# A change to a kernel

A Trainium2 kernel in Tile. Each change is traced through the code before it is run; then its result is given, and at the end why.

## The inputs

The reference program's inputs, by name, type and shape:

~~~text
x: float32 [16, 128, 256]
ctx_512: float32 [16, 128, 128]
itok_BxS2xS_0_7: int32 [16, 128, 128]
L0_attn_W_Q: float32 [16, 256, 64]
L0_attn_b_Q: float32 [16, 64]
L0_attn_W_K: float32 [16, 256, 64]
L0_attn_b_K: float32 [16, 64]
L0_attn_W_V: float32 [16, 256, 64]
L0_attn_b_V: float32 [16, 64]
L0_attn_W_O: float32 [16, 64, 256]
L0_attn_b_O: float32 [256]
L0_xattn_proj_in: float32 [8, 512, 256]
L0_xattn_proj_out: float32 [8, 256, 512]
L0_ffn_router_w: float32 [256, 16]
L0_ffn_wg_r: float32 [16, 256, 64]
L0_ffn_wu_r: float32 [16, 256, 64]
L0_ffn_wd_r: float32 [16, 64, 256]
L0_ffn_wg_s: float32 [2, 256, 128]
L0_ffn_wu_s: float32 [2, 256, 128]
L0_ffn_wd_s: float32 [2, 128, 256]
L1_attn_Wqkv: float32 [256, 768]
L1_attn_Wproj: float32 [256, 256]
L1_attn_bproj: float32 [256]
L1_xattn_Wq: float32 [256, 256]
L1_xattn_bq: float32 [256]
L1_xattn_Wk: float32 [128, 256]
L1_xattn_bk: float32 [256]
L1_xattn_Wv: float32 [128, 256]
L1_xattn_bv: float32 [256]
L1_xattn_Wo: float32 [256, 256]
L1_xattn_bo: float32 [256]
L1_ffn_gate_w: float32 [8, 256]
L1_ffn_gate_b: float32 [8]
L1_ffn_rms_w: float32 [8]
L1_ffn_w1: float32 [8, 256, 512]
L1_ffn_b1: float32 [8, 512]
L1_ffn_w2: float32 [8, 512, 256]
L1_ffn_b2: float32 [8, 256]
~~~

## The kernel

This version passes the check below. Parts that the changes do not touch are left out, as marked.

~~~python
from contextlib import ExitStack, nullcontext
import concourse.bass as bass
import concourse.tile as tile
from concourse import mybir
from concourse.masks import make_identity
from concourse._compat import with_exitstack
F32 = mybir.dt.float32
I32 = mybir.dt.int32
AF = mybir.ActivationFunctionType
ALU = mybir.AluOpType
AX = mybir.AxisListType
P = 128
D = 256
KC = D // P
NB = 16
GB = 4
HB = 2 * GB
TILES = 32
NG = NB // GB
T = GB * P
NH = 16
EPS = 1e-5
EPS_RMS = 2.0 ** -23
@with_exitstack
def kernel_body(ctx: ExitStack, tc: tile.TileContext, a: dict, out: bass.AP):
    nc = tc.nc
    cp = ctx.enter_context(tc.tile_pool(name="const", bufs=1))
    wp = ctx.enter_context(tc.tile_pool(name="dense", bufs=2))
    ap = ctx.enter_context(tc.tile_pool(name="attn", bufs=3))
    xp = ctx.enter_context(tc.tile_pool(name="acts", bufs=NG))
    p2 = ctx.enter_context(tc.tile_pool(name="p2", bufs=2))
    p3 = ctx.enter_context(tc.tile_pool(name="p3", bufs=3))
    p4 = ctx.enter_context(tc.tile_pool(name="p4", bufs=4))
    dp = ctx.enter_context(tc.tile_pool(name="dram", bufs=NG, space=bass.MemoryType.DRAM))
    sp = ctx.enter_context(tc.tile_pool(name="small", bufs=4))
    ps = ctx.enter_context(tc.tile_pool(name="psum", bufs=2, space=bass.MemoryType.PSUM))
    def bank(tag):
        return ps.tile([P, T], F32, tag=tag, name=f"ps{tag}")
    recent = [None]
    def mm(*args, **how):
        recent[0] = nc.tensor.matmul(*args, **how)
        return recent[0]
    def transpose(out_, in_):
        n = in_.shape[0]
        return nc.tensor.transpose(out_, in_, ident[:n, :n])
    def joined(first):
        return nullcontext() if first else tc.high_priority()
    def together(first, *steps):
        for step in steps:
            tc.add_manual_dep(
                first.ins, step.ins.name,
                mybir.DependencyInfo(mybir.DependencyClass.Sync, mybir.DependencyReason.DATA),
                reason="together",
            )
    def load_x(g):
        x = xp.tile([P, GB, D], F32, tag="x", name="x")
        nc.sync.dma_start(
            out=x, in_=a["x"][g * GB:(g + 1) * GB].rearrange("b p d -> p b d")
        )
        return x
    def load_w(tag, size, name, *parts, bufs=None, later=False):
        w = (ap if tag == "attn" else wp).tile([P, size], F32, tag=tag, name=name, bufs=bufs)
        views, at = [], 0
        for part in parts:
            p_, r, c = part.shape
            v = w[:, at:at + r * c].rearrange("p (r c) -> p r c", r=r)
            step = nc.sync.dma_start(out=v, in_=part)
            if later:
                together(step, recent[0])
            views.append(v)
            at += r * c
        return views
    def load_up(name, *parts):
        return load_w("up", 1024, name, *parts, bufs=3)
    def load_down(name, *parts):
        return load_w("down", 14 * P, name, *parts)
    def load_quad(j):
        cols = slice(j * D, (j + 1) * D)
        return load_w(
            "attn", 2048, f"wquad{j}", a["L0_attn_W_Q"][:, :, cols], a["L0_attn_W_K"][:, :, cols],
            a["L0_attn_W_V"][:, :, cols], a["L0_attn_W_O"][:, 2 * j:2 * j + 2, :],
        )
    def load_shared():
        return load_up("wgs", a["L0_ffn_wg_s"], a["L0_ffn_wu_s"]) + load_down(
            "wds", a["L0_ffn_wd_s"]
        )
    xs = [load_x(0)] + [None] * (NG - 1)
    first_quads = [load_quad(j) for j in range(2)]
    ident = cp.tile([P, P], F32, tag="ident", name="ident")
    make_identity(nc, ident)
    ones = cp.tile([P, P], F32, tag="ones", name="ones")
    nc.gpsimd.memset(ones, 1.0)
    pw = bank("M")
    for _ in range(9):
        mm(pw[:, :P], lhsT=ones, rhs=ones, start=True, stop=True)
    mhalf = cp.tile([P, GB], F32, tag="mhalf", name="mhalf")
    nc.gpsimd.memset(mhalf, -0.5)
    def keep_where(t, pattern, base, mult, fill):
        nc.gpsimd.affine_select(
            out=t, in_=t, pattern=pattern, compare_op=ALU.is_ge,
            fill=fill, base=base, channel_multiplier=mult,
        )
    def mask(name, fill, width):
        t = cp.tile([P, P], F32, tag=name, name=name)
        nc.gpsimd.memset(t, 3.0e38)
        if width is None:
            keep_where(t, [[-1, P]], 0, 1, fill)
        else:
            keep_where(t, [[-1, P]], width, 1, fill)
            keep_where(t, [[1, P]], width, -1, fill)
        return t
    causal = mask("causal", -100000.0, None)
    band = mask("band", -1000000000.0, 8)
    hm = cp.tile([P, 8], F32, tag="hm", name="hm")
    hm4 = cp.tile([P, 4], F32, tag="hm4", name="hm4")
    even = cp.tile([P, 2], F32, tag="even", name="even")
    nc.gpsimd.memset(hm, 1.0)
    keep_where(hm, [[-16, 8]], 0, 1, 0.0)
    keep_where(hm, [[16, 8]], 15, -1, 0.0)
    nc.vector.tensor_tensor(hm4, hm[:, 0:4], hm[:, 4:8], ALU.add)
    nc.vector.tensor_reduce(even, hm.rearrange("p (r k) -> p k r", k=2), AX.X, ALU.add)
    order = cp.tile([P, GB, 16], F32, tag="order", name="order")
    nc.gpsimd.iota(
        order, pattern=[[0, GB], [1, 16]], base=-16, channel_multiplier=0,
        allow_small_or_imprecise_dtypes=True,
    )
    before = cp.tile([P, P], F32, tag="before", name="before")
    nc.gpsimd.memset(before, 1.0)
    keep_where(before, [[1, P]], -1, -1, 0.0)
    def count(name, shape, pattern, rows=0):
        t = cp.tile(shape, F32, tag=name, name=name)
        nc.gpsimd.iota(
            t, pattern=pattern, base=0, channel_multiplier=rows,
            allow_small_or_imprecise_dtypes=True,
        )
        return t
    full = count("full", [P, 16, HB], [[0, 16], [P, HB]])
    numbers = count("numbers", [P, TILES], [[1, TILES]])
    def const(name, shape, src):
        t = cp.tile(shape, F32, tag=name, name=name)
        nc.gpsimd.dma_start(out=t, in_=src)
        return t
    def spread(name):
        n = a[name].shape[1]
        return const("b_" + name, [P, n], a[name].to_broadcast([P, n]))
# ... lines 146 to 160 left out
    UNTIL = "until"
    class Stream:
        def __init__(self, gen):
            self.gen, self.at, self.can, self.share, self.over = gen, 0.0, None, 0.0, False
    class Weaver:
        def __init__(self):
            self.now = 0.0
            self.short = []
        def piece(self, t):
# ... lines 170 to 177 left out
            elif isinstance(got, tuple):
                t.at = got[1]
            else:
                self.now += got
                return got
            return 0.0
        def weave(self, main, side=None, us=(1.0, 1.0), last=False):
            main.share = 0.0
            if side is not None:
                side.share = 0.0
            while not main.over or (last and self.short):
                mains = [t for t in (main, side) if t is not None and not t.over]
                free = [t for t in self.short + mains if t.can is None or t.can()]
                assert free, "nothing can go on"
                ready = [t for t in free if t.at <= self.now]
                if ready:
                    t = min(ready, key=lambda t: (t in mains, t.share))
                else:
                    t = min(free, key=lambda t: t.at)
                t.share += self.piece(t) / us[t is side]
                if t.over and t in self.short:
                    self.short.remove(t)
    weaver = Weaver()
    def transposed(x, xT=None):
        if xT is None:
            xT = xp.tile([P, KC, T], F32, tag="xT", name="xT")
        for c in range(KC):
            pt = bank("H")
            for b in range(GB):
                transpose(pt[:, b * P:(b + 1) * P], x[:, b, c * P:(c + 1) * P])
            if c == 0:
                nc.vector.tensor_copy(xT[:, c, :], pt)
            else:
                last = nc.scalar.copy(xT[:, c, :], pt)
        return xT, last
    class Norm:
        def __init__(self, x):
            self.x = x
            self.mv = sp.tile([P, GB, 2], F32, tag="mv", name="mv")
        def bias(self, row):
            nc.gpsimd.tensor_tensor(
                self.x, self.x, row.unsqueeze(1).to_broadcast([P, GB, D]), ALU.add
            )
        def add(self, b, y, scale=None, last=True, later=False):
            r = self.x[:, b, :]
            if scale is None:
                step = nc.vector.tensor_tensor(r, y, r, ALU.add)
            else:
                step = nc.vector.scalar_tensor_tensor(
                    out=r, in0=y, scalar=scale, in1=r, op0=ALU.mult, op1=ALU.add
# ... lines 228 to 230 left out
            if last:
                st = sp.tile([P, 6], F32, tag="st", name="st")
                nc.vector.bn_stats(st, r)
                nc.vector.bn_aggr(self.mv[:, b, :], st)
        def done(self, first=0, n=GB):
            at = slice(first, first + n)
            ve = sp.tile([P, GB], F32, tag="ve", name="ve")
            nc.vector.tensor_scalar(ve[:, at], self.mv[:, at, 1], EPS, None, ALU.add)
            rstd = sp.tile([P, GB], F32, tag="rstd", name="rstd")
            nc.gpsimd.tensor_tensor(rstd[:, at], ve[:, at], mhalf[:, at], ALU.pow)
            for b in range(first, first + n):
                nc.vector.tensor_scalar(
                    self.x[:, b, :], self.x[:, b, :],
                    self.mv[:, b, 0:1], rstd[:, b:b + 1], ALU.subtract, ALU.mult,
                )
    def project(pt, w, cols, xT):
        for c in range(KC):
            mm(pt, lhsT=w[:, c, cols], rhs=xT[:, c, :], start=c == 0, stop=c == KC - 1)
    def load_ctx(g):
        cx = p2.tile([P, GB, P], F32, tag="cx", name="cx", bufs=1)
        nc.sync.dma_start(
            out=cx, in_=a["ctx_512"][g * GB:(g + 1) * GB].rearrange("b k s -> k b s")
        )
        return cx
    def values(xT, w, k):
        v = p3.tile([P, GB, D], F32, tag="v", name="v")
# ... lines 257 to 267 left out
    def softmax(s, seen):
        n = 2 * s.shape[2]
        e = p3.tile([P, n, P], F32, tag="p", name="e")
        scores = e.rearrange("p (s h) k -> p s h k", s=2)
        if seen is not None:
            nc.vector.tensor_tensor(
                scores, s, seen.unsqueeze(1).unsqueeze(1).to_broadcast([P, 2, n // 2, P]), ALU.min
            )
            s = scores
        nmax = sp.tile([P, n], F32, tag="nmax", name="nmax")
# ... lines 278 to 280 left out
        total = sp.tile([P, n], F32, tag="total", name="total")
# ... lines 282 to 286 left out
        inv = sp.tile([P, n], F32, tag="inv", name="inv")
        nc.vector.reciprocal(inv, total)
        nc.gpsimd.tensor_tensor(e, e, inv.unsqueeze(2).to_broadcast([P, n, P]), ALU.mult)
        return e
    def weights_T(e):
        pt = bank("O").rearrange("p (h q) -> p h q", h=4)
        for h in range(4):
            transpose(pt[:, h, :], e[:, h, :])
        eT = p4.tile([P, 4, P], F32, tag="pt", name="eT")
        return eT, nc.scalar.copy(eT, pt)
    xTs = [None] * NG
    heads0 = {}
    def attention0(x, g):
        norm = Norm(x)
        norm.bias(bo0)
        def project_quad(g, j):
            wq, wk, wv, wo = first_quads[j] if g == 0 and j < 2 else load_quad(j)
            xT = xTs[g]
            qT = p2.tile([P, 2, T], F32, tag="qT", name="qT")
            kT = p2.tile([P, 2, T], F32, tag="kT", name="kT")
            for i in range(2):
# ... lines 308 to 317 left out
                yield 3.44
            v = yield from values(xT, wv, KC)
            heads0[g, j] = qT, kT, v, wo
        def scores(j, b):
            qT, kT, _, _ = heads0[g, j]
            at = slice(b * P, (b + 1) * P)
            s = ps.tile([P, 2, T], F32, tag="S", name="psS", bufs=1)[:, :, :D].rearrange(
# ... lines 325 to 335 left out
        def output(j, b, zT):
            po = bank("H")[:, :D]
            for i in range(2):
                mm(po, lhsT=zT[:, i, :], rhs=heads0[g, j][3][:, i, :], start=i == 0, stop=i == 1)
            norm.add(b, po, last=j == 3)
        if (g, 0) not in heads0:
            yield from project_quad(g, 0)
        units = [(j, b) for j in range(4) for b in range(GB)]
        e, eT, zT, at = {}, {}, {}, {}
        for n in range(len(units) + 5):
            if n < 16:
                j, b = units[n]
                e[n] = scores(j, b)
                at["e", n] = weaver.now + 9.0
                yield 0.6
            m = n - 2
            if m in e:
                yield UNTIL, at["e", m]
                eT[m], _ = weights_T(e.pop(m))
                at["t", m] = weaver.now + 2.5
                yield 0.5
            m = n - 5
# ... lines 358 to 362 left out
            if m in eT:
# ... lines 364 to 376 left out
                zT[m] = p3.tile([P, 2, P], F32, tag="z", name="zT")
                nc.vector.tensor_tensor(
                    zT[m], pz, bv0[:, 2 * j:2 * j + 2].unsqueeze(2).to_broadcast([P, 2, P]), ALU.add
                )
                at["z", m] = weaver.now + 2.5
                yield 0.6
            if n < 16 and (n < 12 or g + 1 < NG):
                j, b = units[n]
                if b == 0:
                    ahead = project_quad(g, j + 1) if j < 3 else project_quad(g + 1, 0)
                yield next(ahead)
                if b == 3:
                    assert next(ahead, None) is None
        assert not e and not eT and not zT
        norm.done()
    def attention16(x, qT, kT, v, bv, wo, bo, seen):
        norm = Norm(x)
        norm.bias(bo)
        def scores(b, c):
            at = slice(b * P, (b + 1) * P)
            kb = p2.tile([P, 4, P], F32, tag="kb", name="kb")
            nc.gpsimd.tensor_tensor(
                kb, kT[:, c, at].unsqueeze(1).to_broadcast([P, 4, P]),
                hm4.unsqueeze(2).to_broadcast([P, 4, P]), ALU.mult,
            )
            yield UNTIL, weaver.now + 2.0
            s = ps.tile([P, 2, T], F32, tag="S", name="psS", bufs=1)
            for k in range(2):
# ... lines 405 to 411 left out
        def weigh(b, c, eT):
# ... lines 413 to 423 left out
            if c == 0:
                zT[b] = p3.tile([P, 2, P], F32, tag="z", name="zT16")
            half_z = p2.tile([P, P], F32, tag="hz", name="hz")
            if bv is None:
                nc.scalar.activation(half_z, pz[:, 0, :], AF.Copy, scale=even[:, 0:1])
            else:
                nc.scalar.activation(
                    half_z, pz[:, 0, :], AF.Identity, scale=even[:, 0:1], bias=bv[:, c:c + 1]
# ... lines 432 to 436 left out
        def output(b):
            po = bank("H")[:, :D]
            for k in range(KC):
                mm(po, lhsT=zT[b][:, k, :], rhs=wo[:, k, :], start=k == 0, stop=k == KC - 1)
            norm.add(b, po)
        units = [(b, c) for b in range(GB) for c in range(2)]
        e, eT, zT, at = {}, {}, {}, {}
        for n in range(len(units) + 5):
            if n < 8:
                e[n] = yield from scores(*units[n])
                at["e", n] = weaver.now + 16.0
                yield 1.06
            m = n - 2
            if m in e:
                yield UNTIL, at["e", m]
                got = e.pop(m)
                eT[m] = [weights_T(got[:, 4 * k:4 * k + 4, :]) for k in range(2)]
                at["t", m] = weaver.now + 3.5
                yield 1.0
            m = n - 4
            if ("z", m) in at and units[m][1] == 1:
                yield UNTIL, at["z", m]
                output(units[m][0])
                yield 0.86
            m = n - 3
            if m in eT:
                yield UNTIL, at["t", m]
                weigh(*units[m], eT.pop(m))
                at["z", m] = weaver.now + 3.0
                yield 0.63
        norm.done()
    def queries16(xT, w, bias):
        qT = p2.tile([P, KC, T], F32, tag="qT", name="qT")
        for c in range(KC):
            pq = bank("H")
            project(pq, w, slice(c * P, (c + 1) * P), xT)
            if bias is None:
                nc.vector.tensor_scalar(qT[:, c, :], pq, 0.25, None, ALU.mult)
            else:
                nc.vector.tensor_scalar(
                    qT[:, c, :], pq, bias[:, c:c + 1], 0.25, ALU.add, ALU.mult
# ... lines 478 to 480 left out
    def attention1(x, xT):
        wqkv, wo = load_w("attn", 2048, "wa1", a["L1_attn_Wqkv"], a["L1_attn_Wproj"])
        qT = yield from queries16(xT, wqkv, None)
        kT = p2.tile([P, KC, T], F32, tag="kT", name="kT")
        for c in range(KC):
            pk = bank("H")
            project(pk, wqkv, slice(D + c * P, D + (c + 1) * P), xT)
            nc.scalar.copy(kT[:, c, :], pk)
            yield 1.72
        v = yield from values(xT, wqkv[:, :, 2 * D:3 * D], KC)
        yield from attention16(x, qT, kT, v, None, wo, bp1, band)
    def cross1(x, xT, g):
        wq, wk, wv, wo = load_w(
            "attn", 2048, "wx1",
            a["L1_xattn_Wq"], a["L1_xattn_Wk"], a["L1_xattn_Wv"], a["L1_xattn_Wo"],
        )
        cx = load_ctx(g)
        pc = bank("H")
        for b in range(GB):
            transpose(pc[:, b * P:(b + 1) * P], cx[:, b, :])
        cT = p2.tile([P, 1, T], F32, tag="it", name="cT", bufs=1)
        nc.vector.tensor_copy(cT[:, 0, :], pc)
        yield 0.5
        qT = yield from queries16(xT, wq, bq1)
        kT = p2.tile([P, KC, T], F32, tag="kT", name="kT")
        for c in range(KC):
            pk = bank("H")
            mm(pk, lhsT=wk[:, 0, c * P:(c + 1) * P], rhs=cT[:, 0, :], start=True, stop=True)
            nc.scalar.activation(kT[:, c, :], pk, AF.Identity, bias=bk1[:, c:c + 1])
            yield 0.86
        v = yield from values(cT, wv, 1)
        yield from attention16(x, qT, kT, v, bv1, wo, bo1, None)
    def accumulate(hidden, down, n, us):
        sums = [bank("M").rearrange("p (b d) -> p b d", b=2) for _ in range(2)]
        acc = [sums[b // 2][:, b % 2, :] for b in range(GB)]
        held = hidden(0)
        yield us
        for i in range(n):
            ahead = hidden(i + 1) if i + 1 < n else None
            yield us
            for b in range(GB):
                step = mm(
                    acc[b], lhsT=held[:, b * P:(b + 1) * P], rhs=down(i),
                    start=i == 0 and b % 2 == 0, stop=i == n - 1, skip_group_check=True,
                )
                if i == 0:
                    tc.keep_in_program_order(step)
            held = ahead
            yield 1.72
        return acc
    in_hbm = {}
    transposed_by = {}
    def load_blocks(layer, e, g, w):
        if (layer, e) in in_hbm:
            got, = load_down("wb", in_hbm[layer, e])
            return got.rearrange("p s (q d) -> p s q d", q=2)
        raw, = load_w("up", 1024, "raw", w, bufs=3, later=True)
        raw = raw.rearrange("p (q l) (j d) -> p q l j d", l=2, j=2)
        b00, b01, b10, b11 = (raw[:, :, l, j, :] for l in range(2) for j in range(2))
        t = wp.tile([P, 7, 2 * P], F32, tag="down", name="wb0")
        blocks = t.rearrange("p s (q d) -> p s q d", q=2)
        minus = [(4, b01, b00), (5, b11, blocks[:, 4]), (2, blocks[:, 5], b10), (3, b11, b01)]
        for s, one, two in minus:
            step = nc.gpsimd.tensor_tensor(blocks[:, s], one, two, ALU.subtract)
            together(step, *transposed_by[g])
        for s, one in ((0, b00), (1, b10), (6, b11)):
            together(nc.gpsimd.tensor_copy(blocks[:, s], one), *transposed_by[g])
        held = dp.tile([P, 7, 2 * P], F32, tag=f"wb{layer}", name="wbd", bufs=8)
        nc.gpsimd.dma_start(out=held, in_=t)
        in_hbm[layer, e] = held
        return blocks
    def products(load_up_of, blocks_of, hidden, finish):
        acc = p2.tile([P, 7, 2 * P], F32, tag="acc", name="acc", bufs=1)
        up = {0: load_up_of(0)}
        blocks, h, parts = {}, {}, {}
        def sums(e):
            a00, a01, a10, a11 = (
                h[e].rearrange("p (q l) (i t) -> p q l i t", l=2, i=2)[:, :, l, i, :]
                for i in range(2) for l in range(2)
            )
            early = p3.tile([P, 2, 2, 2 * P], F32, tag="cm", name="cm")
            late = p3.tile([P, 2, 2, 2 * P], F32, tag="cm", name="cm")
            s3, s4, s1, s2 = early[:, 0], early[:, 1], late[:, 0], late[:, 1]
            nc.vector.tensor_tensor(s3, a00, a10, ALU.subtract)
            nc.vector.tensor_tensor(s1, a10, a11, ALU.add)
            nc.vector.tensor_tensor(s2, s1, a00, ALU.subtract)
            nc.vector.tensor_tensor(s4, a01, s2, ALU.subtract)
            parts[e] = a00, a01, a11, s3, s1, s2, s4
        def multiply(e, phase):
            pm = bank("M").rearrange("p (s t) -> p s t", s=2)
            slots = range(2 * phase, min(2 * phase + 2, 7))
            for q in range(2):
                for s in slots:
                    step = mm(
                        pm[:, s % 2, :], lhsT=blocks[e][:, s, q, :], rhs=parts[e][s][:, q, :],
                        start=q == 0 and s % 2 == 0, stop=q == 1, skip_group_check=True,
                    )
                    if q == 0:
                        tc.keep_in_program_order(step)
            if (e, phase) == (7, 3):
                return pm[:, 0, :]
            to = acc[:, slots[0]:slots[-1] + 1, :]
            if e == 0:
                nc.vector.tensor_copy(to, pm[:, :len(slots), :])
            else:
                nc.vector.tensor_tensor(to, pm[:, :len(slots), :], to, ALU.add)
        for e in range(9):
            if e < 8:
                blocks[e] = blocks_of(e)
                h[e] = p2.tile([P, 4, T], F32, tag="h", name="h")
            if e > 0:
                sums(e - 1)
            for c in range(4):
                if e < 8:
                    hidden(h[e][:, c, :], up[e], e, c)
                    yield 1.72
                    if c == 1 and e < 7:
                        up[e + 1] = load_up_of(e + 1)
                if e > 0:
                    last = multiply(e - 1, c)
                    yield 1.72 if c < 3 else 0.86
                if e == 8 and c == 2:
                    t = p3.tile([P, 2, 2, 2 * P], F32, tag="cm", name="y")
                    m1, m2, m4, m7, m5, m6, m3 = (acc[:, s, :] for s in range(7))
                    c00, c01, c10, c11 = t[:, 0, 0], t[:, 1, 0], t[:, 0, 1], t[:, 1, 1]
                    nc.vector.tensor_tensor(c11, m1, m6, ALU.add)
                    nc.gpsimd.tensor_tensor(c01, c11, m5, ALU.add)
                    nc.vector.tensor_tensor(c10, c11, m7, ALU.add)
                    nc.vector.tensor_tensor(c11, c10, m5, ALU.add)
                    nc.vector.tensor_tensor(c10, c10, m4, ALU.subtract)
                    nc.gpsimd.tensor_tensor(c01, c01, m3, ALU.add)
                    nc.gpsimd.tensor_tensor(c00, m1, m2, ALU.add)
        nc.vector.tensor_tensor(c01, last, c01, ALU.add)
        finish(t)
    def products_end(t, norm, scale, done):
        yield UNTIL, weaver.now + 2.5
        for i in (1, 0):
            pt = bank("H").rearrange("p (b d) -> p b d", b=2)
            for b in range(2):
                for j in range(2):
                    transpose(pt[:, b, j * P:(j + 1) * P], t[:, j, i, b * P:(b + 1) * P])
            for b in range(2):
                at = 2 * i + b
                norm.add(at, pt[:, b, :], None if scale is None else scale[:, at:at + 1])
            done(norm, 2 * i)
            yield 0.5
    gates_of = {}
    def gates0(g):
        it = p2.tile([P, GB, P], I32, tag="it", name="it", bufs=1)
        nc.sync.dma_start(
            out=it, in_=a["itok_BxS2xS_0_7"][g * GB:(g + 1) * GB].rearrange("b k s -> k b s")
        )
        cx = load_ctx(g).rearrange("p b s -> p (b s)")
        held = dp.tile([8, T], F32, tag="gates", name="gatesd", bufs=NG)
        for q in range(2):
            chose = []
            for r in range(4):
                t = p4.tile([P, T], F32, tag="cw", name="chose")
                step = nc.vector.scalar_tensor_tensor(
                    out=t, in0=it.rearrange("p b s -> p (b s)"), scalar=float(4 * q + r), in1=cx,
                    op0=ALU.is_equal, op1=ALU.mult,
                )
                together(step, *transposed_by[g])
                chose.append(t)
            yield UNTIL, weaver.now + 3.5
            pg = bank("H")
            for r in range(4):
                mm(
                    pg[32 * r:32 * r + 32, :], lhsT=ones[:, :32], rhs=chose[r],
                    start=True, stop=True,
                )
            sums = p4.tile([P, T], F32, tag="cw", name="sums")
            nc.scalar.copy(sums, pg)
            for r in range(4):
                nc.sync.dma_start(
                    out=held[4 * q + r:4 * q + r + 1, :], in_=sums[32 * r:32 * r + 1, :]
                )
            yield 1.0
        gates_of[g] = held
    def ensemble0(x, xT, g):
        def load(e):
            gt = p2.tile([P, T], F32, tag="sg", name="gt")
            nc.sync.dma_start(out=gt, in_=gates_of[g][e:e + 1, :].to_broadcast([P, T]))
            return load_up(f"we0_{e}", a["L0_xattn_proj_in"][e])[0], gt
        def hidden(h, up, e, c):
            ph = bank("H")
            project(ph, up[0], slice(c * P, (c + 1) * P), xT)
            nc.vector.scalar_tensor_tensor(
                out=h, in0=ph, scalar=0.0, in1=up[1], op0=ALU.max, op1=ALU.mult
            )
        norm = Norm(x)
        yield from products(
            load, lambda e: load_blocks(0, e, g, a["L0_xattn_proj_out"][e]), hidden,
            lambda t: after(
                products_end(t, norm, None, lambda norm, b: norm.done(b, 2)), tail(1, g)
            ),
        )
    def small(tag, n=16, bufs=None):
        return p2.tile([P, GB, n], F32, tag=tag, name=tag, bufs=bufs)
    def narrow(tag):
        return p2.tile([P, GB], F32, tag=tag, name=tag)
    def wide(t, n):
        return t.unsqueeze(2).to_broadcast([P, GB, n])
    routed = {}
    planned = {}
    def route(xT, g):
        pl = bank("H")[:, :GB * 16].rearrange("p (b e) -> p b e", b=GB)
        for b in range(GB):
            for c in range(KC):
                mm(
                    pl[:, b, :], lhsT=xT[:, c, b * P:(b + 1) * P], rhs=rw[:, c, :],
                    start=c == 0, stop=c == KC - 1,
                )
        half = g // 2
        if half not in routed:
            routed[half] = (
                p2.tile([P, 2, HB, 16], F32, tag="r_one", name="r_one", bufs=1),
                p2.tile([P, 2, HB], F32, tag="r_w", name="r_w"),
            )
        mine = slice((g % 2) * GB, (g % 2 + 1) * GB)
        ones_of, weights = (t[:, :, mine] for t in routed[half])
        nm = narrow("r_nm")
# ... lines 703 to 710 left out
        def best(p, k):
            m = narrow(f"r_m{k}")
            nc.vector.tensor_reduce(m, p, AX.X, ALU.max)
            at = small(f"r_at", bufs=1)
            nc.vector.tensor_tensor(at, p, wide(m, 16), ALU.is_equal)
            nc.vector.tensor_tensor(at, at, order, ALU.mult)
            first = narrow(f"r_f{k}")
            nc.vector.tensor_reduce(first, at, AX.X, ALU.min)
            nc.vector.tensor_tensor(ones_of[:, k], at, wide(first, 16), ALU.is_equal)
            return m
        m1 = best(pr, 0)
        rest = small("r_rest", bufs=1)
        nc.vector.scalar_tensor_tensor(
# ... lines 724 to 726 left out
        den = narrow("r_den")
        nc.vector.tensor_tensor(den, m1, m2, ALU.add)
        nc.vector.tensor_scalar(den, den, 1e-9, None, ALU.add)
        nc.vector.reciprocal(den, den)
        for k, m in enumerate((m1, m2)):
            nc.vector.scalar_tensor_tensor(
                out=weights[:, k], in0=m, scalar=0.5, in1=den, op0=ALU.mult, op1=ALU.mult
            )
        yield 0.9
    copies = dp.tile([TILES * P, D], F32, tag="copies", name="copies", bufs=1)
    results = dp.tile([TILES * P, D], F32, tag="results", name="results", bufs=1)
    table = dp.tile([16 * P, 4 * P], F32, tag="table", name="table", bufs=1)
    by_expert = table.rearrange("(e p) n -> p e n", p=P)
    def fill_tables():
        yield UNTIL, 80.0
        rows = a["x"].rearrange("b p d -> (b p) d")
        for k in range(TILES // NB):
            nc.sync.dma_start(out=copies[k * NB * P:(k + 1) * NB * P], in_=rows)
            yield UNTIL, weaver.now + 10.0
        to = table.rearrange("(e p) n -> p e n", p=P)
        for c in range(KC):
            for k, w in enumerate(("wg", "wu")):
                nc.sync.dma_start(
                    out=to[:, :, c * P + 64 * k:c * P + 64 * k + 64],
                    in_=a[f"L0_ffn_{w}_r"][:, c, :].rearrange("p (e m) -> p e m", m=64),
                )
                yield UNTIL, weaver.now + 10.0
        to = table.rearrange("(c r k m) n -> r k m c n", r=2, k=2, m=64)
        for r in range(2):
            for k in range(2):
                nc.sync.dma_start(
                    out=to[r, k][:, :, D:2 * D], in_=a["L0_ffn_wd_r"][64 * r:64 * r + 64]
                )
                yield UNTIL, weaver.now + 10.0
    def plan(half):
        one, _ = routed[half]
# ... lines 763 to 771 left out
        def summed(t, length, work):
            step, now = 1, t
            while step < length:
                to = work[0]
                nc.vector.tensor_tensor(
                    to[:, step:], now[:, step:], now[:, :length - step], ALU.add
                )
                nc.vector.tensor_copy(to[:, :step], now[:, :step])
                work, now, step = work[::-1], to, 2 * step
            return now
        work = p4.tile([P, 2, n, 16], F32, tag="cw", name="r_work")
        held = p4.tile([P, 2, n, 16], F32, tag="cw", name="r_slots")
        nc.vector.tensor_copy(held[:, 0], pr[:, 1])
        upto = summed(held[:, 0], n, [work[:, 0], work[:, 1]])
        at = held[:, 1]
        nc.vector.tensor_tensor(at, upto, held[:, 0], ALU.subtract)
        nc.vector.tensor_tensor(at, at, pr[:, 0], ALU.add)
        more = p4.tile([P, 16, HB], F32, tag="cw", name="r_more")
# ... lines 790 to 792 left out
        tiles = p2.tile([P, 4, 16], F32, tag="r_tiles", name="r_tiles", bufs=1)
        nc.vector.tensor_reduce(tiles[:, 0], more, AX.X, ALU.add)
        ends = summed(tiles[:, 0], 16, [tiles[:, 1], tiles[:, 2]])
        nc.vector.tensor_tensor(tiles[:, 3], ends, tiles[:, 0], ALU.subtract)
        nc.vector.scalar_tensor_tensor(
            out=at, in0=tiles[:, 3].unsqueeze(1).to_broadcast([P, n, 16]), scalar=float(P),
# ... lines 799 to 801 left out
        found = p2.tile([P, n + TILES], F32, tag="r_found", name="r_found", bufs=1)
        nc.vector.tensor_reduce(found[:, :n], at, AX.X, ALU.add)
        ended = p4.tile([P, TILES, 16], F32, tag="cw", name="r_ended")
# ... lines 805 to 811 left out
        places = p2.tile([P, n + TILES], I32, tag="r_places", name="r_places")
        nc.vector.tensor_copy(places, found)
        sent = []
        for b in range(HB):
            for k in range(2):
                j = k * HB + b
                step = nc.gpsimd.indirect_dma_start(
                    out=copies, out_offset=bass.IndirectOffsetOnAxis(places[:, j:j + 1], 0),
                    in_=xs[half * 2 + b // GB][:, b % GB, :], in_offset=None,
# ... lines 821 to 823 left out
                sent.append(step)
                yield UNTIL, weaver.now + 2.0
        planned[half] = places, sent
    def experts0(half):
        groups = (2 * half, 2 * half + 1)
        norms, shared, kept = {}, [], {}
        for g in groups:
            w = {}
            def hidden(i):
                if i == 0:
                    w["g"], w["u"], w["d"] = load_shared()
                cols = slice(i * P, (i + 1) * P)
                pg = bank("H")
                project(pg, w["g"], cols, xTs[g])
                pu = bank("H")
                project(pu, w["u"], cols, xTs[g])
                sg = p2.tile([P, T], F32, tag="sg", name="sg")
                nc.scalar.activation(sg, pg, AF.Tanh, scale=0.5)
                nc.vector.scalar_tensor_tensor(
                    out=sg, in0=sg, scalar=1.0, in1=pg, op0=ALU.add, op1=ALU.mult
                )
                hT = p2.tile([P, T], F32, tag="hT", name="hT")
                shared.append(nc.vector.scalar_tensor_tensor(
                    out=hT, in0=sg, scalar=0.5, in1=pu, op0=ALU.mult, op1=ALU.mult
                ))
                return hT
            acc = yield from accumulate(hidden, lambda i: w["d"][:, i, :], 2, 3.44)
            norms[g] = Norm(xs[g])
            if g == groups[0]:
                kept[g] = p2.tile([P, 7, D], F32, tag="acc", name="kept", bufs=1)
            else:
                kept[g] = wp.tile([P, 7, D], F32, tag="down", name="kept")
# ... lines 856 to 859 left out
        w, rows, xsT, hh, hT, y = {}, {}, {}, {}, {}, {}
        def load_pair(t):
            if t % 2 == 0:
                w[t] = wp.tile([P, 2, 4 * P], F32, tag="up", name="wt", bufs=3)
            else:
                w[t] = p3.tile([P, 2, 4 * P], F32, tag="cm", name="wt")
            for c in range(2):
                j = 2 * HB + 2 * t + c
                steps, (expert,) = nc.values_load_multi_w_load_instructions(
                    places[0:1, j:j + 1], [mybir.EngineType.SP], min_val=0, max_val=15,
                    skip_runtime_bounds_check_because="a count of experts, at most 15",
                )
                if t < 2:
                    together(steps[0], shared[-1])
                nc.sync.dma_start(
                    out=w[t][:, c, :], in_=by_expert[:, bass.ds(expert, 1), :]
                )
        def load_rows(t):
            rows[t // 4] = p2.tile([P, 8, D], F32, tag="h", name="rows")
            for first, n in ((0, 1), (1, 3)) if t == 0 else ((0, 4),):
                at = (t + first) * 2 * P
                step = nc.sync.dma_start(
                    out=rows[t // 4][:, 2 * first:2 * (first + n), :],
                    in_=copies[at:at + n * 2 * P].rearrange("(c p) d -> p c d", p=P),
                )
                together(step, *sent)
        def turn(t):
            pt = bank("H").rearrange("p (c f q) -> p c f q", c=2, f=KC)
            for c in range(2):
                for f in range(KC):
                    transpose(
                        pt[:, c, f, :], rows[t // 4][:, 2 * (t % 4) + c, f * P:(f + 1) * P]
                    )
            xsT[t] = p2.tile([P, 2, KC, P], F32, tag="hT", name="xsT")
            nc.scalar.copy(xsT[t], pt)
        def first(t):
# ... lines 896 to 903 left out
            th, hh[t] = (
                p2.tile([P, 2, 2, 64], F32, tag="sg", name="hh")[:, k] for k in range(2)
# ... lines 906 to 911 left out
        def turn_back(t):
            ph = bank("H")[:, :P]
            transpose(ph, hh.pop(t).rearrange("p c m -> p (c m)"))
            hT[t] = p2.tile([P, P], F32, tag="hz", name="hT2")
            nc.scalar.copy(hT[t], ph)
        def second(t):
            if t % 3 == 0:
                y[t // 3] = wp.tile([P, 6, D], F32, tag="down", name="y")
            for c in range(2):
# ... lines 921 to 928 left out
                if c == 0:
                    nc.scalar.copy(to, py)
                else:
                    nc.vector.tensor_copy(to, py)
            del hT[t]
            if t % 3 == 2 or t == pairs - 1:
                k, at = 2 * (t % 3 + 1), (t - t % 3) * 2 * P
                nc.sync.dma_start(
# ... lines 937 to 942 left out
        for n in range(pairs + 3):
            if n < pairs:
                if n % 4 == 1 and n + 3 < pairs:
                    load_rows(n + 3)
                if n + 2 < pairs:
                    load_pair(n + 2)
                turn(n)
                if n in (1, 2):
                    g = groups[n - 1]
                    for b in range(GB):
                        norms[g].add(b, kept[g][:, b, :], last=False, later=True)
                yield 0.5
            if 0 <= n - 1 < pairs:
# ... lines 956 to 963 left out
        def collect():
            yield UNTIL, weaver.now + 5.0
            _, weights = routed[half]
            for g in groups:
                for b in range(GB):
                    at = (g % 2) * GB + b
                    got = p4.tile([P, 2, D], F32, tag="cw", name="got")
                    for k in range(2):
                        j = k * HB + at
                        nc.gpsimd.indirect_dma_start(
                            out=got[:, k, :], out_offset=None, in_=results,
                            in_offset=bass.IndirectOffsetOnAxis(places[:, j:j + 1], 0),
                        )
                    yield UNTIL, weaver.now + 4.0
                    for k in range(2):
                        norms[g].add(
# ... lines 980 to 984 left out
    def gate1(xT):
# ... lines 986 to 993 left out
        lo = small("g_l", 8)
        nc.vector.tensor_tensor(lo, pl, gb.unsqueeze(1).to_broadcast([P, GB, 8]), ALU.add)
        sq = small("g_s", 8)
        nc.vector.tensor_tensor(sq, lo, lo, ALU.mult)
        ms = narrow("g_ms")
        nc.vector.tensor_reduce(ms, sq, AX.X, ALU.add)
        nc.vector.tensor_scalar(ms, ms, 0.125, EPS_RMS, ALU.mult, ALU.add)
        rs = narrow("g_rs")
        nc.gpsimd.tensor_tensor(rs, ms, mhalf, ALU.pow)
        nc.vector.tensor_tensor(lo, lo, wide(rs, 8), ALU.mult)
        nc.vector.tensor_tensor(
            lo, lo, rms.unsqueeze(1).to_broadcast([P, GB, 8]), ALU.mult
        )
        nm = narrow("g_nm")
        nc.vector.tensor_reduce(nm, lo, AX.X, ALU.max, negate=True)
        nc.vector.tensor_tensor(lo, lo, wide(nm, 8), ALU.add)
        nc.scalar.activation(lo, lo, AF.Exp, scale=2.0)
        g = p2.tile([P, GB], F32, tag="g_g", name="g_g", bufs=4)
        nc.vector.tensor_reduce(g, lo, AX.X, ALU.add)
        nc.vector.reciprocal(g, g)
        den = narrow("g_d")
        nc.vector.tensor_scalar(den, g, 1e-6, None, ALU.add)
        nc.vector.reciprocal(den, den)
        nc.vector.tensor_tensor(g, g, den, ALU.mult)
        return g
    def experts1(x, xT, g, ng):
        def load(e):
            return load_up(f"we1_{e}", a["L1_ffn_w1"][e])[0]
        def hidden(h, up, e, c):
            ph = bank("H")
            project(ph, up, slice(c * P, (c + 1) * P), xT)
            nc.scalar.activation(h, ph, AF.Gelu, bias=b1[:, 4 * e + c:4 * e + c + 1])
        norm = Norm(x)
        for b in range(GB):
            nc.vector.scalar_tensor_tensor(
                out=x[:, b, :], in0=b2sum, scalar=ng[:, b:b + 1], in1=x[:, b, :],
                op0=ALU.mult, op1=ALU.add,
            )
        yield from products(
            load, lambda e: load_blocks(1, e, g, a["L1_ffn_w2"][e]), hidden,
            lambda t: after(products_end(t, norm, ng, lambda norm, b: store(norm, g, b))),
        )
    written = [-1] * NG
    extra = [None] * NG
    def tail(number, g):
        if number >= 0:
            yield UNTIL, weaver.now + 7.0
        xTs[g], last = transposed(xs[g], xTs[g])
        transposed_by[g] = [last]
        yield 0.9
        if number == 0:
            yield from gates0(g)
        elif number in (1, 4):
            yield UNTIL, weaver.now + 2.5
            if number == 4:
                extra[g] = yield from gate1(xTs[g])
            else:
                yield from route(xTs[g], g)
                if written[g ^ 1] == 1:
                    yield from plan(g // 2)
        written[g] = number
    def store(norm, g, b):
        norm.done(b, 2)
        at = g * GB + b
        nc.sync.dma_start(
            out=out[at:at + 2].rearrange("b p d -> p b d"), in_=norm.x[:, b:b + 2, :]
        )
    def after(*gens):
        def both():
            for gen in gens:
                yield from gen
        weaver.short.append(Stream(both()))
    def run(number, g):
        if number == 2:
            yield lambda: g in planned
            yield from experts0(g)
            return
        yield lambda: written[g] == number - 1
        x, xT = xs[g], xTs[g]
        if number == 0:
            yield from attention0(x, g)
        elif number == 1:
            yield from ensemble0(x, xT, g)
        elif number == 3:
            yield from attention1(x, xT)
        elif number == 4:
            yield from cross1(x, xT, g)
        else:
            yield from experts1(x, xT, g, extra[g])
        if number not in (1, 5):
            after(tail(number, g))
    def chain(*layers):
        for layer in layers:
            yield from run(*layer)
    def sum_biases():
        pb = bank("H")[:, :D]
        mm(pb, lhsT=ones[0:8, :], rhs=b2, start=True, stop=True)
        nc.vector.tensor_copy(b2sum, pb)
        yield 0.5
    b2sum = cp.tile([P, D], F32, tag="b2sum", name="b2sum")
    def begin(g):
        if g > 0:
            yield UNTIL, 20.0 * g
            xs[g] = load_x(g)
            yield UNTIL, 20.0 * g + 10.0
        yield from tail(-1, g)
    weaver.short += [Stream(begin(g)) for g in range(NG)]
    dense = Stream(chain(
        (1, 0), (1, 1), (2, 0), (1, 2), (1, 3), (2, 1), (5, 0), (5, 1), (5, 2), (5, 3),
    ))
    weaver.short.append(Stream(fill_tables()))
    weaver.weave(Stream(chain((0, 0), (0, 1))))
    weaver.short.append(Stream(sum_biases()))
    weaver.weave(Stream(chain((0, 2), (0, 3))), dense, (82.0, 170.0))
    weaver.weave(Stream(chain((3, 0), (4, 0))), dense, (68.0, 60.0))
    weaver.weave(Stream(chain((3, 1), (4, 1))), dense, (68.0, 120.0))
    weaver.weave(Stream(chain((3, 2), (4, 2), (3, 3), (4, 3))), dense, (68.0, 110.0))
    weaver.weave(dense, last=True)
def _layouts(inputs):
    import numpy as np
    v = {k: np.asarray(t) for k, t in inputs.items()}
    def chunks(w):
        *lead, k, n = w.shape
        w = w.reshape(*lead, k // P, P, n)
        return np.swapaxes(w, -3, -2)
    def heads(w):
        return np.transpose(w, (1, 0, 2)).reshape(w.shape[1], -1)
    o = {k: v[k] for k in ("x", "ctx_512", "itok_BxS2xS_0_7")}
    for k in ("W_Q", "W_K", "W_V"):
        o[f"L0_attn_{k}"] = chunks(heads(v[f"L0_attn_{k}"]))
    o["L0_attn_W_O"] = chunks(v["L0_attn_W_O"].reshape(-1, D))
    for k in ("b_Q", "b_K"):
        o[f"L0_attn_{k}"] = v[f"L0_attn_{k}"].reshape(8, P).T
    o["L0_attn_b_V"] = v["L0_attn_b_V"].reshape(1, -1)
    o["L0_attn_b_O"] = v["L0_attn_b_O"].reshape(1, -1)
    for k in ("proj_in", "proj_out"):
        o[f"L0_xattn_{k}"] = chunks(np.swapaxes(v[f"L0_xattn_{k}"], 1, 2))
    o["L0_ffn_router_w"] = chunks(v["L0_ffn_router_w"])
    for k in ("wg_r", "wu_r", "wg_s", "wu_s"):
        o[f"L0_ffn_{k}"] = chunks(heads(v[f"L0_ffn_{k}"]))
    for k in ("wd_r", "wd_s"):
        o[f"L0_ffn_{k}"] = chunks(v[f"L0_ffn_{k}"].reshape(-1, D))
    o["L1_attn_Wqkv"] = chunks(v["L1_attn_Wqkv"])
    o["L1_attn_Wproj"] = chunks(v["L1_attn_Wproj"])
    o["L1_attn_bproj"] = v["L1_attn_bproj"].reshape(1, -1)
    for k in ("Wq", "Wk", "Wv"):
        o[f"L1_xattn_{k}"] = chunks(v[f"L1_xattn_{k}"])
    o["L1_xattn_Wo"] = chunks(v["L1_xattn_Wo"])
    for k in ("bq", "bk"):
        o[f"L1_xattn_{k}"] = v[f"L1_xattn_{k}"].reshape(KC, P).T
    for k in ("bv", "bo"):
        o[f"L1_xattn_{k}"] = v[f"L1_xattn_{k}"].reshape(1, -1)
    o["L1_ffn_gate_w"] = chunks(v["L1_ffn_gate_w"].T)
    for k in ("gate_b", "rms_w"):
        o[f"L1_ffn_{k}"] = v[f"L1_ffn_{k}"].reshape(1, -1)
    for k in ("w1", "w2"):
        o[f"L1_ffn_{k}"] = chunks(v[f"L1_ffn_{k}"])
    o["L1_ffn_b1"] = v["L1_ffn_b1"].reshape(32, P).T
    o["L1_ffn_b2"] = v["L1_ffn_b2"]
    return {k: np.ascontiguousarray(t) for k, t in o.items()}
def kernel(**inputs):
    import concourse.bacc as _bacc
    from concourse.bass_utils import run_bass_kernel_spmd as _run
    nc = _bacc.Bacc("TRN2", target_bir_lowering=False, num_devices=1)
    arrays, args = {}, {}
    for name, t in _layouts(inputs).items():
        arrays[f"in_{name}"] = t
        args[name] = nc.dram_tensor(
            f"in_{name}", t.shape, mybir.dt.from_np(t.dtype), kind="ExternalInput"
        ).ap()
    out = nc.dram_tensor("out_0", (NB, P, D), F32, kind="ExternalOutput").ap()
# ... lines 1165 to 1169 left out
~~~

## The check

Each version is built for the chip and then run in the instruction-level simulator with its race detector on. The run must end, and the outputs must be finite and agree with the reference within bounds. A version can fail by a data race, a semaphore race, a deadlock, NaN or inf, wrong values, a read of memory that it has not written, or a refusal by the build. The simulator fills memory that was never written with NaN and refuses most reads of bytes that still belong to an earlier tile. Tile gives a tile its slot at its first write; tiles of one tag take their slots in the order in which the code first writes them, while other ready work may be reordered; a deadlock over slots is found when the kernel is built. The race detector takes semaphore waits and drains, with what follows from them, as order. Queue order serves between TensorE's matmuls and transposes, except in the row-tile case below; on another engine it does not order a compute instruction's write after an earlier compute instruction's read, whatever the distance. It also counts as data races, when nothing orders them, two engines on one PSUM bank and 32-partition quadrant, reads included; two matmuls from different row tiles of one tiling mode into one bank and quadrant; and two Pool instructions in which different Q7 cores both read or both write the same 16 partitions, the cores being counted from each operand's start partition. A wait on an engine's compute instruction covers its earlier compute instructions. Most reads of SBUF or PSUM bytes last written under another tensor's name are refused, padding included.

## Change 1, to the kernel above

~~~diff
--- before.py
+++ after.py
@@ -549,7 +549,7 @@
         nc.gpsimd.dma_start(out=held, in_=t)
         in_hbm[layer, e] = held
         return blocks
-    def products(load_up_of, blocks_of, hidden, finish):
+    def products(load_up_of, blocks_of, hidden, finish, between=None):
         acc = p2.tile([P, 7, 2 * P], F32, tag="acc", name="acc", bufs=1)
         up = {0: load_up_of(0)}
         blocks, h, parts = {}, {}, {}
@@ -584,22 +584,28 @@
                 nc.vector.tensor_copy(to, pm[:, :len(slots), :])
             else:
                 nc.vector.tensor_tensor(to, pm[:, :len(slots), :], to, ALU.add)
-        for e in range(9):
-            if e < 8:
-                blocks[e] = blocks_of(e)
-                h[e] = p2.tile([P, 4, T], F32, tag="h", name="h")
-            if e > 0:
-                sums(e - 1)
+        steps = [(0, None), (1, 0), (2, 1), (3, 2), (4, 3), (5, 4), (6, 5), (7, 6), (None, 7)]
+        if between is not None:
+            steps[4:5] = [(None, 3), (4, None)]
+        for new, old in steps:
+            if new is not None:
+                if new == 4 and old is None:
+                    yield from between()
+                    up[4] = load_up_of(4)
+                blocks[new] = blocks_of(new)
+                h[new] = p2.tile([P, 4, T], F32, tag="h", name="h")
+            if old is not None:
+                sums(old)
             for c in range(4):
-                if e < 8:
-                    hidden(h[e][:, c, :], up[e], e, c)
+                if new is not None:
+                    hidden(h[new][:, c, :], up[new], new, c)
                     yield 1.72
-                    if c == 1 and e < 7:
-                        up[e + 1] = load_up_of(e + 1)
-                if e > 0:
-                    last = multiply(e - 1, c)
+                    if c == 1 and new < 7 and (new != 3 or between is None):
+                        up[new + 1] = load_up_of(new + 1)
+                if old is not None:
+                    last = multiply(old, c)
                     yield 1.72 if c < 3 else 0.86
-                if e == 8 and c == 2:
+                if old == 7 and c == 2:
                     t = p3.tile([P, 2, 2, 2 * P], F32, tag="cm", name="y")
                     m1, m2, m4, m7, m5, m6, m3 = (acc[:, s, :] for s in range(7))
                     c00, c01, c10, c11 = t[:, 0, 0], t[:, 1, 0], t[:, 0, 1], t[:, 1, 1]
@@ -657,7 +663,7 @@
                 )
             yield 1.0
         gates_of[g] = held
-    def ensemble0(x, xT, g):
+    def ensemble0(x, xT, g, between):
         def load(e):
             gt = p2.tile([P, T], F32, tag="sg", name="gt")
             nc.sync.dma_start(out=gt, in_=gates_of[g][e:e + 1, :].to_broadcast([P, T]))
@@ -674,6 +680,7 @@
             lambda t: after(
                 products_end(t, norm, None, lambda norm, b: norm.done(b, 2)), tail(1, g)
             ),
+            between,
         )
     def small(tag, n=16, bufs=None):
         return p2.tile([P, GB, n], F32, tag=tag, name=tag, bufs=bufs)
@@ -1016,7 +1023,7 @@
         nc.vector.reciprocal(den, den)
         nc.vector.tensor_tensor(g, g, den, ALU.mult)
         return g
-    def experts1(x, xT, g, ng):
+    def experts1(x, xT, g, ng, between):
         def load(e):
             return load_up(f"we1_{e}", a["L1_ffn_w1"][e])[0]
         def hidden(h, up, e, c):
@@ -1032,6 +1039,7 @@
         yield from products(
             load, lambda e: load_blocks(1, e, g, a["L1_ffn_w2"][e]), hidden,
             lambda t: after(products_end(t, norm, ng, lambda norm, b: store(norm, g, b))),
+            between,
         )
     written = [-1] * NG
     extra = [None] * NG
@@ -1063,7 +1071,8 @@
             for gen in gens:
                 yield from gen
         weaver.short.append(Stream(both()))
-    def run(number, g):
+    def run(number, g, *then):
+        between = (lambda: run(*then)) if then else None
         if number == 2:
             yield lambda: g in planned
             yield from experts0(g)
@@ -1073,13 +1082,13 @@
         if number == 0:
             yield from attention0(x, g)
         elif number == 1:
-            yield from ensemble0(x, xT, g)
+            yield from ensemble0(x, xT, g, between)
         elif number == 3:
             yield from attention1(x, xT)
         elif number == 4:
             yield from cross1(x, xT, g)
         else:
-            yield from experts1(x, xT, g, extra[g])
+            yield from experts1(x, xT, g, extra[g], between)
         if number not in (1, 5):
             after(tail(number, g))
     def chain(*layers):
@@ -1099,15 +1108,15 @@
         yield from tail(-1, g)
     weaver.short += [Stream(begin(g)) for g in range(NG)]
     dense = Stream(chain(
-        (1, 0), (1, 1), (2, 0), (1, 2), (1, 3), (2, 1), (5, 0), (5, 1), (5, 2), (5, 3),
+        (1, 0), (1, 1), (2, 0), (1, 2), (1, 3), (5, 0, 2, 1), (5, 1), (5, 2), (5, 3),
     ))
     weaver.short.append(Stream(fill_tables()))
     weaver.weave(Stream(chain((0, 0), (0, 1))))
     weaver.short.append(Stream(sum_biases()))
     weaver.weave(Stream(chain((0, 2), (0, 3))), dense, (82.0, 170.0))
-    weaver.weave(Stream(chain((3, 0), (4, 0))), dense, (68.0, 60.0))
-    weaver.weave(Stream(chain((3, 1), (4, 1))), dense, (68.0, 120.0))
-    weaver.weave(Stream(chain((3, 2), (4, 2), (3, 3), (4, 3))), dense, (68.0, 110.0))
+    weaver.weave(Stream(chain((3, 0), (4, 0))), dense, (68.0, 75.0))
+    weaver.weave(Stream(chain((3, 1), (4, 1))), dense, (68.0, 90.0))
+    weaver.weave(Stream(chain((3, 2), (4, 2), (3, 3), (4, 3))), dense, (68.0, 85.0))
     weaver.weave(dense, last=True)
 def _layouts(inputs):
     import numpy as np
~~~

### Trace

1. Hunks, in the diff's order.
 - `products(..., between=None)`: a new parameter.
 - The loop over `e` becomes a loop over `steps` of `(new, old)`. It touches, among others, tags `h`, `down`, `up`, `cm`, `acc` and PSUM tag `M`. With `between`, `steps[4:5]` becomes `(None, 3), (4, None)`, and `yield from between()` runs before `up[4]`, `blocks[4]` and `h[4]`.
 - `ensemble0` and `experts1` pass `between` on.
 - `run(number, g, *then)` builds `between` from `then`.
 - The dense chain drops `(2, 1)` as its own layer and carries `(5, 0, 2, 1)`.
 - Three weave weights change.

2. Loop without `between`. The pairs are (0,None), (1,0) … (7,6), (None,7), which equal the old e = 0, 1 … 7, 8. The prefetch condition reduces to `new < 7`. The end block moves from `e == 8` to `old == 7`, the same trip. `(1, 0)` to `(1, 3)` and `(5, 1)` to `(5, 3)` therefore emit what they did before.

3. Loop with `between`, used by `(5, 0)` only. The list is (0,None), (1,0), (2,1), (3,2), (None,3), (4,None), (5,4), (6,5), (7,6), (None,7). Trip (3,2): `new != 3` is false, so `up[4]` is not loaded early. Trip (None,3): `sums(3)`, then `multiply(3, 0..3)`. Trip (4,None): `between()`, then `up[4] = load_up_of(4)`, `blocks[4]`, `h[4]` and the four hidden chunks. Trip (5,4) reads `up[5]`, which was loaded at c == 1 of trip 4. Every dictionary entry is set before it is read, and `last` and `t` are set on the last trip. The Python indices are sound.

4. `run(5, 0, 2, 1)`: `then = (2, 1)`, so `between` yields from `run(2, 1)`. That first yields `lambda: g in planned` with its own g = 1. `planned[1]` is set by `plan(1)` from the tail of the later of groups 2 and 3, and both `(1, 2)` and `(1, 3)` precede this layer in the chain. The start of `(5, 0)` needs `written[0] == 4`, which follows from `(4, 0)` on the main stream. No circular wait among generators shows; `piece`, which handles the callable, is partly left out.

5. Which tiles of `products` are live across `between()`? The `h`, `blocks` and `parts` of e = 0 to 3 are used up by trip (None,3). `up[3]` was last read in trip (3,2). Not used up is `acc = p2.tile([P, 7, 2 * P], F32, tag="acc", name="acc", bufs=1)`. Its first write is `multiply(0, 0)`, through `nc.vector.tensor_copy(to, ...)`. After the break it is read and written again by `multiply(4..7, ...)` through `nc.vector.tensor_tensor(to, pm..., to, ALU.add)`, and it is read at the end through `acc[:, s, :]`. It is live for the whole of `experts0(1)`.

6. Does `experts0` use that tag? With half = 1, groups = (2, 3). For g = 2: `kept[g] = p2.tile([P, 7, D], F32, tag="acc", name="kept", bufs=1)`. This is the same pool `p2`, the same tag and a single slot. For g = 3 the tile comes from `wp`, tag `down`. The write of `kept` lies in the left-out lines 856 to 859, but `norms[g].add(b, kept[g][:, b, :], last=False, later=True)` reads `kept` afterwards, so it must be written before that. In the version before, `(2, 1)` stood between whole `products` calls, so the previous `acc` had finished.

7. Can `kept` get its slot? A slot frees when all accessors of the earlier tile are done. The accessors of `acc` include `multiply(4..7)` and the final combination. Question: could the scheduler simply move those ahead of the write of `kept`, since reordering of ready work is allowed? They are ready only if nothing of theirs depends on `kept`. This is followed through PSUM next.

8. PSUM tag `M` has `bufs=2`, from `ps`. In `experts0`, `accumulate` takes both for group 2: `sums = [bank("M")... for _ in range(2)]`. It returns `acc`, four [P, 256] views over those two tiles. The printed consumer of the result is `acc = yield from accumulate(...)`, followed by the creation of `kept`; the lines that move the sums are not printed, yet `kept[g]` is the only holder that is later read, by `norms[g].add`. So both group-2 `M` tiles stay held until `kept[2]` is written.

9. Group 3 runs `accumulate` again and needs two more `M` tiles. These are first written after those of group 2 and need the group-2 tiles released. Then, after `between()`, `multiply(4, 0)` calls `bank("M")` in trip (5,4). Tiles of one tag are first written in code order, so that tile comes after group 3's, hence after group 2's are released.

10. Closing the chain: the write of `kept[2]` waits for the release of `acc`. That release waits for `multiply(4, 0)` among others. `multiply(4, 0)` needs an `M` slot, which waits for group 3's tiles and they for group 2's. Group 2's release waits for its copy into `kept[2]`. This is a cycle over slots of `acc` and `M`, with no dependence on engine timing. No reordering breaks it, since each link is either a data dependence or a slot in tag order.

11. Could the slot instead be handed over early, so that the fault would be a stale read of `acc`? The release depends on all accessors of the tile, the later ones included, so there is no early hand-over. The cycle stands, and it is met when the scheduler finds nothing to issue.

12. Remaining places, briefly. Tag `h`: `rows` are written between `h[3]` and `h[4]`, with two slots; `rows` are freed by `turn`, so `h[4]` only waits. Tag `down`: `kept[3]`, then the `y` tiles, then `blocks[4]`; `kept[3]` is freed by its adds at n = 2, and the two slots serve in turn.

13. Tag `up`: the pair tiles `wt` and `load_shared` precede `up[4]`; this order is why the early load was suppressed, and it holds. Tag `cm`: `early` and `late` of e = 3 end with `multiply(3, 3)`, before `wt` needs them. Tag `hT` and tag `sg` are not used by `experts1`. Each of these empties by itself; none repairs the `acc` cycle.

14. Weave weights alter only the interleaving of emission and cannot remove step 10, because `acc` of `(5, 0)` is created before and used after `experts0(1)` within one stream. No new operand dtype or engine is introduced.

15. Weighing. One fault is certain on every schedule: the single `acc` slot is asked for by `kept` while the first `acc` still has accumulations to come that lie behind it in the `M` order. It arises while the kernel is being built, before any value could be wrong or any race seen. The part not printed is the copy into `kept`, whose existence follows from its reader. The forecast is a deadlock over slots, found at the build.

Verdict before the run: it deadlocks (chance of passing: 4 in 100).

### Result

The version deadlocked.

~~~text
DeadlockException: Deadlock detected!
Tile wa1_10841 (needed by I-10842, InstDMACopy from kernel.py::67) is waiting for a slot of tag 'attn' of pool 'attn' (bufs=3); all of that tag's slots are held by wa1_9467, wx1_10226, wx1_8039.
Tile cx_11612 (needed by I-11613, InstDMACopy from kernel.py::251) is waiting for a slot of tag 'cx' (without tag= or offset=, a tile's tag is its name) of pool 'p2' (bufs=1); all of that tag's slots are held by cx_10231.
Tile rows_8659 (needed by I-8660, InstDMACopy from kernel.py::888) is waiting for a slot of tag 'h' of pool 'p2' (bufs=2); all of that tag's slots are held by rows_8393, rows_8430.
Tile kept_8210 (needed by I-8211, InstTensorCopy from kernel.py::864) is waiting for a slot of tag 'acc' of pool 'p2' (bufs=1); all of that tag's slots are held by acc_7306.
Tile psM_8215 (needed by I-8329, InstMatmult from kernel.py::41) is waiting for a slot of tag 'M' of pool 'psum' (bufs=2); all of that tag's slots are held by psM_8118, psM_8119.
Tile xsT_8428 (needed by I-8429, InstTensorCopy from kernel.py::901) is waiting for a slot of tag 'hT' of pool 'p2' (bufs=2); all of that tag's slots are held by hT_8231, hT_8285.
Tile wt_8593 (needed by I-8597, InstDMACopy from kernel.py::881) is waiting for a slot of tag 'up' of pool 'dense' (bufs=3); all of that tag's slots are held by wt_8396, wt_8414, wt_8462.
Tile psO_8830 (needed by I-8831, InstMatmult from kernel.py::45) is waiting for a slot of tag 'O' of pool 'psum' (bufs=2); all of that tag's slots are held by psO_8644, psO_8765.
If the tiles on a line above must be live at the same time, raise bufs= for their tag or give some of them another tag.
  line 1174, in kernel: with tile.TileContext(nc) as tc:
~~~

## Trying a fix

Step 10 found this: `kept_8210` waits for the `acc` slot held by `acc_7306`, and `psM_8215` for `psM_8118` and `psM_8119`. The first group's `kept` needs a slot outside `acc`; `cm` holds 4 KiB, its four read blocks, and adds no space.

~~~diff
--- before.py
+++ after.py
@@ -858,5 +858,5 @@
             norms[g] = Norm(xs[g])
             if g == groups[0]:
-                kept[g] = p2.tile([P, 7, D], F32, tag="acc", name="kept", bufs=1)
+                kept[g] = p3.tile([P, GB, D], F32, tag="cm", name="kept")
             else:
                 kept[g] = wp.tile([P, 7, D], F32, tag="down", name="kept")
~~~

`early` and `late` of e = 3 end before the pause, so `kept` gets a `cm` slot and frees both `M` banks. The pair tiles of t = 1 and 3 take the other two slots; the adds at n = 1 free `kept` before t = 5 is loaded. The left-out copies likely write only `GB` blocks; a wider index would be refused. A fault hidden behind the deadlock, in the new overlap of streams, is the larger risk. Chance of passing: 78 in 100.

The patched version passed the check.

The passing run confirms that moving the first group's `kept` out of `acc` cures the deadlock, with the interleaving kept; the patched version was not run on a chip. That the left-out copies write only `GB` blocks was a guess, which the pass fits. Given up is one of the three `cm` slots until the adds at n = 1, in `experts0(0)` too, though only half 1 needed it. The three weave weights were not tested alone.

## Why change 1 failed

The deciding rule is that tiles of one tag are first written in code order and a slot frees only after the old tile's last use; the first half is the check's statement, the second is how Tile releases tiles. Before the change the layer order protected the `kept` line: `(2, 1)` ran between whole `products` calls, so every use of the previous `acc` stood before `kept` in the code and none waited for an `M` bank behind it.

On a chip. The build stops while the instructions are being ordered, so no program exists and nothing reaches a chip.

The trace in hindsight. The forecast was right. Steps 5 to 10 decided it. The message prints the two slot waits, for `acc` and for `M`; what keeps those slots held is read from the code.

Step 13's "Each of these empties by itself" is false for the failing version: `hT` is on the list, held by `hT_8231` and `hT_8285`, and `up` by three `wt` tiles. Step 12's "so `h[4]` only waits" leaves out that `rows_8659` itself waits on two held `rows`. Both looked at the tags apart from the stuck write of `kept`; the patched version passes with these tags unchanged, so those waits were backed up behind it.

Steps 6 and 8 rested on the left-out copy into `kept`; the InstTensorCopy that needs `kept_8210` supports it. Step 4 left `piece` open; the build's stop came elsewhere, and the patched version runs through it.

To carry over. When a change runs one generator in the middle of another, list the tiles that the outer one holds across the break and look for their tags, with their `bufs`, in everything the inner one writes.
